# Catch-up blocks for joining user tiles: block schedule, bias ring and staging, and the order of the bias broadcast on the tensor engine

A Trainium2 kernel in raw Bass, reviewed for correctness before it was run.

## The reference

~~~python
import numpy as np
import jax
import jax.numpy as jnp
def _softmax(x, axis=-1):
    return jax.nn.softmax(x, axis=axis)
def _gelu(x):
    return jax.nn.gelu(x, approximate=True)
def _silu(x):
    return jax.nn.silu(x)
def _sigmoid(x):
    return jax.nn.sigmoid(x)
def _layernorm(x, axis=-1, eps=1e-05):
    m = jnp.mean(x, axis=axis, keepdims=True)
    v = jnp.var(x, axis=axis, keepdims=True)
    return (x - m) / jnp.sqrt(v + eps)
def _scatter_add(tgt, idx, src, axis=0):
    return tgt.at[idx].add(src)
def _segment_sum(src, seg, n):
    return jax.ops.segment_sum(src, seg, n)
kernel_name = 'mk_rec_standalone_d1_rec_r8_a6f00c'
def setup_inputs(seed: int=0):
    np.random.seed(seed)
    _w = jnp.asarray
    def _rec_inputs():
        import jax
        import jax.numpy as jnp
        _rk = jax.random.key(seed)
        r_sequence_ids = jax.random.randint(jax.random.fold_in(_rk, 1), (1024, 200), 35, 109962, jnp.int32)
        return r_sequence_ids
    r_sequence_ids = _rec_inputs()
    def _L0_rec_setup():
        import jax, jax.numpy as jnp
        import numpy as np
        N_ITEMS = 12500
        HIDDEN = 512
        BATCH = 64
        SEQ = 200
        key = jax.random.key(seed)
        k1, k2, k3 = jax.random.split(key, 3)
        sequence_ids = jax.random.randint(k1, (BATCH, SEQ), 0, 13750, dtype=jnp.int64 if jax.config.jax_enable_x64 else jnp.int32)
        emb_table = jax.random.normal(k2, (N_ITEMS, HIDDEN), dtype=jnp.float32) * 0.02
        proj_w = jax.random.normal(k3, (HIDDEN, N_ITEMS), dtype=jnp.float32) * 0.02
        proj_b = jnp.zeros((N_ITEMS,), dtype=jnp.float32)
        return {'sequence_ids': sequence_ids, 'emb_table': emb_table, 'proj_w': proj_w, 'proj_b': proj_b}
    _L0_rec_all = _L0_rec_setup()
    _L0_rec_in = {k: v for k, v in _L0_rec_all.items() if k in ('emb_table', 'proj_w', 'proj_b')}
    del _L0_rec_all
    return {'r_sequence_ids': r_sequence_ids, 'L0_rec_emb_table': _L0_rec_in['emb_table'], 'L0_rec_proj_w': _L0_rec_in['proj_w'], 'L0_rec_proj_b': _L0_rec_in['proj_b']}
def reference(r_sequence_ids, L0_rec_emb_table, L0_rec_proj_w, L0_rec_proj_b):
    import jax
    import jax.numpy as jnp
    def _L0_rec_ref(sequence_ids, emb_table, proj_w, proj_b):
        import jax, jax.numpy as jnp
        import numpy as np
        N_ITEMS = 12500
        HIDDEN = 512
        BATCH = 64
        SEQ = 200
        valid = sequence_ids < emb_table.shape[0]
        safe_ids = jnp.where(valid, sequence_ids, 0)
        seq_emb = emb_table[safe_ids]
        seq_emb = seq_emb * valid[..., None].astype(seq_emb.dtype)
        denom = jnp.maximum(valid.sum(axis=1, keepdims=True).astype(seq_emb.dtype), 1.0)
        user_repr = seq_emb.sum(axis=1) / denom
        logits = user_repr @ proj_w + proj_b
        return logits
    y = _L0_rec_ref(r_sequence_ids, L0_rec_emb_table, L0_rec_proj_w, L0_rec_proj_b)
    return y
_drawn_inputs = setup_inputs
def setup_inputs(seed=0):
    import zlib
    import numpy as np
    out = dict(_drawn_inputs(seed))
    spreads = {'L0_rec_proj_b': (0.0, 0.1)}
    factors = {'L0_rec_emb_table': 2.918, 'L0_rec_proj_w': 2.914}
    for name, (base, spread) in spreads.items():
        noise = np.random.default_rng([zlib.crc32(name.encode()), seed]).standard_normal(out[name].shape)
        drawn = base * np.exp(spread * noise) if base else spread * noise
        out[name] = jnp.asarray(drawn.astype(out[name].dtype))
    for name, factor in factors.items():
        out[name] = (out[name] * factor).astype(out[name].dtype)
    return out
~~~

## The kernel before

This version passed the check below.

~~~python
import concourse.bass as bass
from concourse import mybir
from contextlib import ExitStack
def mean_embedding_projection(nc, ids, table, proj, bias, out, FAST=36,
                              JOIN=(0, 5, 10, 15, 20, 24, 29, 33)):
    F32, F32R, BF16 = mybir.dt.float32, mybir.dt.float32r, mybir.dt.bfloat16
    I32, U32 = mybir.dt.int32, mybir.dt.uint32
    ALU, ACT, AX = mybir.AluOpType, mybir.ActivationFunctionType, mybir.AxisListType
    P = 128
    USERS, SEQ = ids.shape
    ITEMS, HID = table.shape
    TILES = USERS // P
    K = HID // P
    TOP = 8
    BW = 500
    NB = ITEMS // BW
    CH = 4
    BACK = 2
    TURNS = TOP // BACK
    LISTED = -(-FAST // TOP) * TOP
    PARTS = FAST // CH
    CHUNKS = PARTS * TILES
    SORT_AT = (2, 3, 4, 5, 6)
    CATCH = 0
    BLOCKS = JOIN[-1] - CATCH + NB
    RAW, SPLIT, BIAS, STAGE, ROWS, LISTS = 2, 4, 3, 2, 4, 2
    POOL_TILES = 4
    BANKS = 6
    LEAD_W = SPLIT + RAW - 1
    LEAD_BIAS = 2
    PART_AT = (0, 32, 64)
    BIAS_ROWS = PART_AT[-1] + NB
    LEAD_LOW = SPLIT - 1
    HIGH_AFTER, LOW_AFTER, BIAS_AFTER = (5, 7), (4, 6), (2, 3)
    MORE = -(-(SEQ - FAST) // TOP)
    AGAIN = LISTED - FAST
    KEY_OPS = 4
    SORT_OPS = KEY_OPS + 2 * (LISTED // TOP)
    assert NB <= PART_AT[1] and BIAS_ROWS <= P
    assert len(SORT_AT) == LISTED // TOP and CH == 4 and PARTS >= 3 and NB * BW == ITEMS and PARTS * CH == FAST and TOP % CH == 0 and PARTS * POOL_TILES % ROWS == 0
    assert len(JOIN) == TILES and JOIN[0] == 0 and min(y - x for x, y in zip(JOIN, JOIN[1:])) > CATCH and TILES % POOL_TILES == 0 and POOL_TILES % LISTS == 0
    def tiles(q):
        here = [t for t in range(TILES) if JOIN[t] <= q < (JOIN[t] - CATCH if t else 0) + NB]
        return here[0], len(here)
    items, own = [], []
    for q in range(BLOCKS):
        if q in JOIN[1:]:
            items += [(b, JOIN.index(q), 1) for b in range(q - CATCH, q)]
        own.append(len(items))
        items.append((q, *tiles(q)))
    ITEMS_OF = [range(own[q - 1] + 1 if q else 0, own[q] + 1) for q in range(BLOCKS)]
    def after_item(i):
        return sum(n for _, _, n in items[:i + 1])
    def last_use(b):
        return max((i for i, item in enumerate(items) if item[0] == b), default=-1)
    def freed_by(i, behind):
        return [b for b in range(behind - 1, BLOCKS) if last_use(b - behind) == i]
    most_tiles = max(tiles(q)[1] for q in range(BLOCKS))
    def due(q):
        def step(c):
            t, j = divmod(c, PARTS)
            return max(0, JOIN[t - 1] - 2 - (j + 1) * (JOIN[t - 1] - JOIN[t]) // PARTS)
        return [c for c in range(PARTS, CHUNKS) if step(c) == q]
    assert sorted(sum(map(due, range(BLOCKS)), [])) == list(range(PARTS, CHUNKS))
    def gathered(c):
        return CH * (c // ROWS + 1)
    w_view = proj.rearrange("(k p) n -> p k n", p=P)
    out_view = out.rearrange("(m p) n -> p m n", p=P)
    ids_view = ids.rearrange("(m p) s -> p m s", p=P)
    bias_view = bias.rearrange("(b n) -> b n", n=BW)
    ctx = ExitStack()
    with ctx:
        def sb(name, shape, dt):
            return ctx.enter_context(nc.sbuf_tensor(name, shape, dt))
        def sem(name):
            return ctx.enter_context(nc.semaphore(name))
        ids_sb = sb("ids_sb", [P, TILES, SEQ], I32)
        shift = sb("shift", [P, SEQ], F32)
        key = sb("key", [P, SEQ], F32)
        top = sb("top", [P, LISTED], F32)
        index = sb("index", [P, LISTS, LISTED], U32)
        count = sb("count", [P, TILES], F32)
        count1 = sb("count1", [P, TILES], F32)
        inv_count = sb("inv_count", [P, TILES], F32)
        limit = sb("limit", [P, MORE], I32)
        over = sb("over", [P, TILES, MORE], F32)
        ones = sb("ones", [P, 1], F32)
        zero = sb("zero", [P, 1], F32)
        hit = sb("hit", [1, TILES, MORE], F32)
        rounds_f = sb("rounds_f", [1, 2 * TILES], F32)
        need = sb("need", [1, 2 * TILES], I32)
        rows = sb("rows", [P, ROWS, CH, HID], F32)
        sums = sb("sums", [P, CH, HID], F32)
        total = sb("total", [P, HID], F32)
        mean = sb("mean", [P, HID], F32)
        ident = sb("ident", [P, P], F32)
        mean_hi = sb("mean_hi", [P, TILES, K * P], F32R)
        mean_lo = sb("mean_lo", [P, TILES, K * P], F32R)
        fb_key = sb("fb_key", [P, SEQ + AGAIN], F32)
        fb_top = sb("fb_top", [P, TOP], F32)
        fb_index = sb("fb_index", [P, TOP], U32)
        fb_rows = sb("fb_rows", [P, BACK + 1, HID], F32)
        w_raw = sb("w_raw", [P, RAW, K, BW], F32)
        w_hi = sb("w_hi", [P, SPLIT, K, BW], F32R)
        w_lo = sb("w_lo", [P, SPLIT, K, BW], F32R)
        bias_raw = sb("bias_raw", [BIAS_ROWS, BW], F32)
        bias_parts = sb("bias_parts", [BIAS_ROWS, BW], BF16)
        pick = sb("pick", [BIAS_ROWS, NB], BF16)
        bias_sb = sb("bias_sb", [P, BIAS, BW], F32)
        stage = sb("stage", [P, STAGE, most_tiles, BW], F32)
        valid = stage[:, 0].rearrange("p m n -> p (m n)")[:, 0:TILES * SEQ].rearrange("p (t s) -> p t s", t=TILES)
        acc = ctx.enter_context(nc.psum_tensor("acc", [P, BANKS, 512], F32))
        turned = ctx.enter_context(nc.psum_tensor("turned", [P, K * P], F32))
        overs = turned[0:1]
        spread = ctx.enter_context(nc.psum_tensor("spread", [P, 512], F32))
        s_ids0 = sem("first_ids_loaded")
        s_ids = sem("ids_loaded")
        s_const = sem("constants_set")
        s_ident = sem("identity_built")
        s_sort = sem("sort_steps")
        s_index = sem("index_ready")
        s_count = sem("count_steps")
        s_overs = sem("overs_summed")
        s_need = sem("needs_ready")
        s_zeroed = sem("chunks_zeroed")
        s_rows = [sem(f"rows_gathered{i}") for i in range(ROWS)]
        s_summed = sem("chunks_summed")
        s_folded = sem("sums_folded")
        s_mean = sem("means_ready")
        s_turned = sem("means_turned")
        s_mean_hi = sem("mean_hi_ready")
        s_mean_lo = sem("mean_lo_ready")
        s_fb = [sem(f"branch_steps{t}") for t in range(TILES)]
        s_fb_go = sem("branch_index_ready")
        s_fb_rows = sem("branch_rows_gathered")
        s_pool_passed = sem("pool_passed")
        s_dve_passed = sem("dve_passed")
        s_raw = [sem(f"w_loaded{i}") for i in range(RAW)]
        s_bias_zero = sem("bias_rows_zeroed")
        s_bias_raw = sem("bias_loaded")
        s_bias_hi = sem("bias_high_ready")
        s_bias_parts = sem("bias_split_steps")
        s_pick = sem("pick_steps")
        s_spread = sem("bias_spread")
        s_bias = sem("bias_ready")
        s_w_hi = sem("w_hi_ready")
        s_w_lo = sem("w_lo_ready")
        s_product = sem("products_done")
        s_moved = sem("banks_freed")
        s_stored = [sem(f"stored{i}") for i in range(STAGE)]
        block = ctx.enter_context(nc.Block())
        def further(engine, t):
            return (engine.value_load(need[0:1, bass.ds(t + TILES, 1)], min_val=0, max_val=MORE),
                    engine.value_load(need[0:1, bass.ds(t, 1)], min_val=0, max_val=MORE * TILES))
        @block.sync
        def _(sp):
            def load_w(q):
                if q >= RAW:
                    sp.wait_ge(s_w_lo, q - RAW + 1)
                sp.dma_start(w_raw[:, q % RAW], w_view[:, :, bass.ts(q % NB, BW)]).then_inc(s_raw[q % RAW], 16)
            sp.dma_start(ids_sb[:, 0], ids_view[:, 0]).then_inc(s_ids0, 16)
            sp.dma_start(ids_sb[:, 1:], ids_view[:, 1:]).then_inc(s_ids, 16)
            sp.wait_ge(s_bias_zero, 1)
            for at in PART_AT:
                sp.dma_start(bias_raw[at:at + NB], bias_view).then_inc(s_bias_raw, 16)
            for q in range(LEAD_W):
                load_w(q)
            for i, (q, first, n) in enumerate(items):
                for b in freed_by(i - 1, SPLIT + RAW):
                    load_w(b)
                sp.wait_ge(s_moved, BANKS + after_item(i))
                sp.dma_start(out_view[:, first:first + n, bass.ts(q % NB, BW)],
                             stage[:, i % STAGE, 0:n]).then_inc(s_stored[i % STAGE], 16)
            for i in range(STAGE):
                sp.wait_ge(s_stored[i], 16 * len(range(i, len(items), STAGE)))
        @block.gpsimd
        def _(pool):
            def alone():
                pool.sem_inc(s_pool_passed, 1)
            pool.memset(ident[:], 0.0).then_inc(s_ident, 1)
            pool.wait_ge(s_ident, 1)
            pool.affine_select(out=ident[:], in_=ident[:], compare_op=ALU.not_equal, fill=1.0, base=0,
                               pattern=[[-1, P]], channel_multiplier=1).then_inc(s_ident, 1)
            pool.iota(limit[:], pattern=[[TOP, MORE]], base=FAST, channel_multiplier=0).then_inc(s_ident, 1)
            def gather(dst, column):
                return pool.indirect_dma_start(
                    out=dst, out_offset=None, in_=table,
                    in_offset=bass.IndirectOffsetOnAxis(ap=column, axis=0),
                    bounds_check=ITEMS - 1, oob_is_err=False)
            with pool.Fori(0, TILES // POOL_TILES) as i:
                for tt in range(POOL_TILES):
                    t = POOL_TILES * i + tt
                    for j in range(PARTS):
                        buf = (PARTS * tt + j) % ROWS
                        if CH * j % TOP == 0:
                            pool.wait_ge(s_index, LISTED // TOP * t + (CH * j // TOP + 1))
                        pool.wait_ge(s_zeroed, PARTS * t + (j + 1))
                        alone()
                        for c in range(CH):
                            gather(rows[:, buf, c, :], index[:, tt % LISTS, CH * j + c:CH * j + c + 1]).then_inc(
                                s_rows[buf], 16)
                    pool.wait_ge(s_need, 1)
                    rounds, rounds_before = further(pool, t)
                    with pool.If(rounds > 0):
                        with pool.Fori(0, rounds) as r:
                            for turn in range(TURNS):
                                pool.wait_ge(s_fb_go, TURNS * (rounds_before + r) + (turn + 1))
                                alone()
                                for c in range(BACK):
                                    gather(fb_rows[:, c, :], fb_index[:, BACK * turn + c:BACK * turn + c + 1]).then_inc(
                                        s_fb_rows, 16)
        @block.scalar
        def _(act):
            def clear(c):
                if c >= ROWS:
                    act.wait_ge(s_summed, c - ROWS + 1)
                nc.scalar.activation(rows[:, c % ROWS].rearrange("p c d -> p (c d)"),
                                     zero[:, 0:1].to_broadcast([P, CH * HID]), ACT.Copy).then_inc(s_zeroed, 1)
            def w_high(q):
                if q >= SPLIT:
                    act.wait_ge(s_product, after_item(last_use(q - SPLIT)))
                act.wait_ge(s_raw[q % RAW], 16 * (q // RAW + 1))
                nc.scalar.activation(w_hi[:, q % SPLIT], w_raw[:, q % RAW], ACT.Copy).then_inc(s_w_hi, 1)
            def mean_high(t):
                act.wait_ge(s_turned, t + 1)
                nc.scalar.activation(mean_hi[:, t], turned[:], ACT.Copy).then_inc(s_mean_hi, 1)
            def bias_copy(q):
                act.wait_ge(s_spread, q + 1)
                if q >= BIAS:
                    act.wait_ge(s_moved, BANKS + after_item(last_use(q - BIAS)))
                nc.scalar.activation(bias_sb[:, q % BIAS], spread[:, 0:BW], ACT.Copy).then_inc(s_bias, 1)
            act.wait_ge(s_const, 1)
            for c in range(ROWS):
                clear(c)
            act.wait_ge(s_bias_raw, 16 * len(PART_AT))
            nc.scalar.activation(bias_parts[:], bias_raw[:], ACT.Copy).then_inc(s_bias_hi, 1)
            for q in range(RAW):
                w_high(q)
            for c in range(PARTS):
                clear(c + ROWS)
                if c in BIAS_AFTER:
                    bias_copy(BIAS_AFTER.index(c))
                if c in HIGH_AFTER:
                    w_high(RAW + HIGH_AFTER.index(c))
            mean_high(0)
            for q in range(BLOCKS):
                if q + LEAD_BIAS < BLOCKS:
                    bias_copy(q + LEAD_BIAS)
                for c in due(q):
                    if c + ROWS < CHUNKS:
                        clear(c + ROWS)
                for i in ITEMS_OF[q]:
                    for b in freed_by(i, SPLIT):
                        w_high(b)
                if q + 2 in JOIN:
                    mean_high(JOIN.index(q + 2))
        @block.vector
        def _(dve):
            def alone():
                dve.sem_inc(s_dve_passed, 1)
            def keys(dst, t, step, at):
                dve.tensor_scalar(shift[:], ids_sb[:, t], 0.0, float(ITEMS), ALU.is_lt, ALU.mult).then_inc(step, 1)
                dve.wait_ge(step, at + 1)
                dve.tensor_tensor(dst, shift[:], ids_sb[:, t], ALU.add).then_inc(step, 1)
                dve.wait_ge(step, at + 2)
                dve.tensor_scalar(dst, dst, 0.0, -1.0, ALU.max, ALU.mult).then_inc(step, 1)
                dve.wait_ge(step, at + 3)
                dve.tensor_scalar(dst, dst, float(ITEMS), 0.0, ALU.add, ALU.max).then_inc(step, 1)
                dve.wait_ge(step, at + 4)
            def sort(t, rounds=range(LISTED // TOP)):
                at = SORT_OPS * t
                if 0 in rounds:
                    keys(key[:], t, s_sort, at)
                for r in rounds:
                    eight = top[:, TOP * r:TOP * (r + 1)]
                    dve.max(eight, key[:]).then_inc(s_sort, 1)
                    dve.wait_ge(s_sort, at + KEY_OPS + 2 * r + 1)
                    dve.tensor_scalar(index[:, t % LISTS, TOP * r:TOP * (r + 1)], eight, -1.0, float(ITEMS),
                                      ALU.mult, ALU.add).then_inc(s_index, 1)
                    dve.match_replace(key[:], eight, key[:], -1.0).then_inc(s_sort, 1)
                    dve.wait_ge(s_sort, at + KEY_OPS + 2 * r + 2)
            def add_further(t):
                rounds, rounds_before = further(dve, t)
                with dve.If(rounds > 0):
                    keys(fb_key[:, 0:SEQ], t, s_fb[t], 0)
                    at = KEY_OPS
                    for r in range(LISTED // TOP):
                        dve.max(fb_top[:], fb_key[:, 0:SEQ]).then_inc(s_fb[t], 1)
                        dve.wait_ge(s_fb[t], at + 2 * r + 1)
                        dve.match_replace(fb_key[:, 0:SEQ], fb_top[:], fb_key[:, 0:SEQ], -1.0).then_inc(s_fb[t], 1)
                        dve.wait_ge(s_fb[t], at + 2 * r + 2)
                    at += 2 * (LISTED // TOP) + 1
                    dve.tensor_copy(fb_key[:, SEQ:], fb_top[:, TOP - AGAIN:]).then_inc(s_fb[t], 1)
                    dve.wait_ge(s_fb[t], at)
                    per_round = 2 * TURNS + 2
                    with dve.Fori(0, rounds) as r:
                        step = per_round * r + at
                        dve.max(fb_top[:], fb_key[:]).then_inc(s_fb[t], 1)
                        dve.wait_ge(s_fb[t], step + 1)
                        alone()
                        dve.match_replace(fb_key[:], fb_top[:], fb_key[:], -1.0).then_inc(s_fb[t], 1)
                        dve.tensor_scalar(fb_index[:], fb_top[:], -1.0, float(ITEMS), ALU.mult, ALU.add)
                        for turn in range(TURNS):
                            dve.memset(fb_rows[:, 0:BACK, :], 0.0).then_inc(s_fb_go, 1)
                            done = TURNS * (rounds_before + r) + (turn + 1)
                            dve.wait_ge(s_fb_rows, 16 * BACK * done)
                            dve.tensor_reduce(fb_rows[:, BACK, :],
                                              fb_rows[:, 0:BACK, :].rearrange("p c d -> p d c"),
                                              AX.X, ALU.add).then_inc(s_fb[t], 1)
                            dve.wait_ge(s_fb[t], step + (2 + 2 * turn + 1))
                            dve.tensor_tensor(sums[:, 0, :], sums[:, 0, :], fb_rows[:, BACK, :], ALU.add).then_inc(s_fb[t], 1)
                            dve.wait_ge(s_fb[t], step + (2 + 2 * turn + 2))
                            alone()
            def add_chunk(c):
                t, j = divmod(c, PARTS)
                if j == 0:
                    return
                if j == 1:
                    dve.wait_ge(s_rows[(c - 1) % ROWS], 16 * gathered(c - 1))
                else:
                    dve.wait_ge(s_summed, c)
                if j == PARTS - 1:
                    add_further(t)
                dve.wait_ge(s_rows[c % ROWS], 16 * gathered(c))
                dve.tensor_tensor(sums[:], rows[:, (c - 1) % ROWS] if j == 1 else sums[:], rows[:, c % ROWS],
                                  ALU.add).then_inc(s_summed, 2 if j == 1 else 1)
                if j == PARTS - 1:
                    half = CH // 2
                    dve.wait_ge(s_summed, c + 1)
                    dve.tensor_tensor(sums[:, 0:half], sums[:, 0:half], sums[:, half:], ALU.add).then_inc(s_folded, 1)
                    dve.wait_ge(s_folded, 2 * t + 1)
                    dve.tensor_tensor(total[:], sums[:, 0], sums[:, 1], ALU.add).then_inc(s_folded, 1)
            def mean_of(t):
                dve.wait_ge(s_folded, 2 * (t + 1))
                dve.tensor_scalar(mean[:], total[:], inv_count[:, t:t + 1], None, ALU.mult).then_inc(s_mean, 1)
            def mean_low(t):
                dve.wait_ge(s_mean_hi, t + 1)
                dve.tensor_tensor(mean_lo[:, t], turned[:], mean_hi[:, t].bitcast(F32), ALU.subtract).then_inc(
                    s_mean_lo, 1)
            def w_low(q):
                dve.wait_ge(s_w_hi, q + 1)
                dve.tensor_tensor(w_lo[:, q % SPLIT], w_raw[:, q % RAW], w_hi[:, q % SPLIT].bitcast(F32),
                                  ALU.subtract).then_inc(s_w_lo, 1)
            def move_out(i):
                q, _, n = items[i]
                dve.wait_ge(s_bias, q + 1)
                if i >= STAGE:
                    dve.wait_ge(s_stored[i % STAGE], 16 * (i // STAGE))
                for m in range(n):
                    r = after_item(i) - n + m
                    dve.wait_ge(s_product, r + 1)
                    dve.tensor_tensor(stage[:, i % STAGE, m], acc[:, r % BANKS, 0:BW],
                                      bias_sb[:, q % BIAS], ALU.add).then_inc(s_moved, 1)
            dve.memset(zero[:], 0.0).then_inc(s_const, 1)
            dve.memset(bias_raw[:], 0.0).then_inc(s_bias_zero, 1)
            dve.memset(ones[:], 1.0).then_inc(s_moved, BANKS)
            dve.wait_ge(s_ids0, 16)
            sort(0)
            dve.wait_ge(s_ids, 16)
            dve.tensor_scalar(valid, ids_sb[:], float(ITEMS), None, ALU.is_lt).then_inc(s_count, 1)
            dve.wait_ge(s_count, 1)
            dve.tensor_reduce(count[:], valid, AX.X, ALU.add).then_inc(s_count, 1)
            dve.wait_ge(s_count, 2)
            dve.wait_ge(s_ident, 3)
            dve.tensor_tensor(over[:], count[:].rearrange("p (t o) -> p t o", o=1).to_broadcast([P, TILES, MORE]),
                              limit[:].rearrange("p (o r) -> p o r", o=1).to_broadcast([P, TILES, MORE]),
                              ALU.is_gt).then_inc(s_count, 1)
            dve.tensor_scalar(count1[:], count[:], 1.0, None, ALU.max).then_inc(s_count, 1)
            dve.wait_ge(s_count, 4)
            dve.reciprocal(inv_count[:], count1[:]).then_inc(s_count, 1)
            dve.wait_ge(s_ident, 2)
            low, lowest = (slice(at, at + NB) for at in PART_AT[1:])
            dve.tensor_tensor(pick[:], ident[0:BIAS_ROWS, 0:NB], ident[0:BIAS_ROWS, low], ALU.add).then_inc(s_pick, 1)
            dve.wait_ge(s_pick, 1)
            dve.tensor_tensor(pick[:], pick[:], ident[0:BIAS_ROWS, lowest], ALU.add).then_inc(s_pick, 1)
            dve.wait_ge(s_bias_hi, 1)
            dve.tensor_tensor(bias_parts[low], bias_raw[low], bias_parts[low], ALU.subtract)
            dve.tensor_tensor(bias_raw[lowest], bias_raw[lowest], bias_parts[lowest], ALU.subtract).then_inc(s_bias_parts, 1)
            dve.wait_ge(s_bias_parts, 1)
            dve.tensor_copy(bias_parts[lowest], bias_raw[lowest]).then_inc(s_bias_parts, 1)
            dve.wait_ge(s_bias_parts, 2)
            dve.tensor_tensor(bias_parts[lowest], bias_raw[lowest], bias_parts[lowest], ALU.subtract).then_inc(
                s_bias_parts, 1)
            for c in range(PARTS):
                add_chunk(c)
                if c == 2:
                    sort(1)
                if c == 3:
                    dve.wait_ge(s_count, 5)
                    dve.wait_ge(s_overs, 1)
                    dve.tensor_scalar(hit[:].rearrange("o t r -> o (t r)"), overs[0:1, 0:TILES * MORE], 1.0, None,
                                      ALU.min).then_inc(s_count, 1)
                    dve.wait_ge(s_count, 6)
                    dve.memset(rounds_f[:, 0:1], 0.0)
                    for t in range(1, TILES):
                        dve.tensor_reduce(rounds_f[:, t:t + 1], hit[:, 0:t].rearrange("o t r -> o (t r)"), AX.X, ALU.add)
                    dve.tensor_reduce(rounds_f[:, TILES:], hit[:], AX.X, ALU.add).then_inc(s_count, 1)
                    dve.wait_ge(s_count, 7)
                    dve.tensor_copy(need[:], rounds_f[:]).then_inc(s_need, 1)
                    dve.wait_ge(s_need, 1)
                if c in LOW_AFTER:
                    w_low(LOW_AFTER.index(c))
            mean_of(0)
            mean_low(0)
            for q in range(len(LOW_AFTER), LEAD_LOW):
                w_low(q)
            for q in range(BLOCKS):
                for c in due(q):
                    add_chunk(c)
                    if c // PARTS + 1 < TILES:
                        sort(c // PARTS + 1, [r for r in range(LISTED // TOP) if c % PARTS == SORT_AT[r]])
                if q + 2 in JOIN:
                    mean_of(JOIN.index(q + 2))
                for i in ITEMS_OF[q]:
                    for b in freed_by(i - 1, SPLIT):
                        w_low(b)
                    move_out(i)
                if q + 2 in JOIN:
                    mean_low(JOIN.index(q + 2))
        @block.tensor
        def _(pe):
            def turn(t):
                pe.wait_ge(s_mean, t + 1)
                if t:
                    pe.wait_ge(s_mean_lo, t)
                for k in range(K):
                    last = nc.tensor.transpose(turned[:, k * P:(k + 1) * P], mean[:, k * P:(k + 1) * P], ident[:])
                last.then_inc(s_turned, 1)
            def spread_bias(q, j):
                if q:
                    pe.wait_ge(s_bias, j + q)
                block = (j + q) % NB
                nc.tensor.matmul(spread[:, 0:BW], pick[:, bass.ds(block, 1)].to_broadcast([BIAS_ROWS, P]), bias_parts[:],
                                 start=True, stop=True).then_inc(s_spread, 1)
            def products(i, j):
                q, first, n = items[i]
                if i == own[q] and q + LEAD_BIAS < BLOCKS:
                    spread_bias(q + LEAD_BIAS, j)
                pe.wait_ge(s_w_lo, j + (q + 1))
                buf = (j + q) % SPLIT
                for m in range(n):
                    r = j * n + (after_item(i) - n + m)
                    pe.wait_ge(s_moved, r + 1)
                    bank = acc[:, bass.ds(r % BANKS, 1), 0:BW].rearrange("p o n -> p (o n)")
                    for k in range(K):
                        hi, lo = (x[:, first + m, k * P:(k + 1) * P] for x in (mean_hi, mean_lo))
                        high, low = (x[:, bass.ds(buf, 1), k].rearrange("p o n -> p (o n)") for x in (w_hi, w_lo))
                        nc.tensor.matmul(bank, hi, high, start=k == 0, stop=False)
                        nc.tensor.matmul(bank, hi, low, start=False, stop=False)
                        last = nc.tensor.matmul(bank, lo, high, start=False, stop=k == K - 1)
                    last.then_inc(s_product, 1)
            pe.wait_ge(s_count, 3)
            pe.wait_ge(s_moved, BANKS)
            nc.tensor.matmul(overs[0:1, 0:TILES * MORE], ones[:], over[:].rearrange("p t r -> p (t r)"),
                             start=True, stop=True).then_inc(s_overs, 1)
            pe.wait_ge(s_pick, 2)
            pe.wait_ge(s_bias_parts, 3)
            for q in range(LEAD_BIAS):
                spread_bias(q, 0)
            pe.wait_ge(s_ident, 2)
            turn(0)
            q = 0
            while q < BLOCKS:
                first, n = tiles(q)
                pe.wait_ge(s_mean_lo, first + n)
                if q + 1 in JOIN:
                    turn(JOIN.index(q + 1))
                for i in ITEMS_OF[q][:-1]:
                    products(i, 0)
                run = 1
                while q + run < BLOCKS and tiles(q + run) == (first, n) and q + run + 1 not in JOIN \
                        and q + run != BLOCKS - LEAD_BIAS:
                    run += 1
                if run > 1:
                    with pe.Fori(0, run) as j:
                        products(own[q], j)
                else:
                    products(own[q], 0)
                q += run
_INS = ["r_sequence_ids", "L0_rec_emb_table", "L0_rec_proj_w", "L0_rec_proj_b"]
def kernel(**inputs):
    import numpy as _np
    import concourse.bacc as _bacc
    from concourse import mybir as _mybir
    from concourse.bass_utils import run_bass_kernel_spmd as _run
    nc = _bacc.Bacc("TRN2", target_bir_lowering=False, num_devices=1)
    arrays, args = {}, []
    for name in _INS:
        a = _np.ascontiguousarray(inputs[name])
        arrays[f"in_{name}_dram"] = a
        args.append(nc.dram_tensor(f"in_{name}_dram", a.shape, _mybir.dt.from_np(a.dtype), kind="ExternalInput").ap())
    shape = (arrays["in_r_sequence_ids_dram"].shape[0], arrays["in_L0_rec_proj_w_dram"].shape[1])
    args.append(nc.dram_tensor("out_0_dram", shape, _mybir.dt.float32, kind="ExternalOutput").ap())
    mean_embedding_projection(nc, *args)
    r = _run(nc, [arrays], core_ids=[0])
    return r.results[0]["out_0_dram"]
~~~

## The change

A user tile that joins the projection late now first multiplies the two preceding weight blocks, whose splits are still resident, so the whole sweep takes 56 weight blocks in place of 58. The bias ring grows from three to five slots so that the older blocks' biases are still there for the catch-up items. The raw bias rows move into the second staging slot, which is idle at that time, to pay for the larger ring. On a join block the tensor engine issues the bias broadcast ahead of the catch-up products, so the scalar engine can copy it while they run.

~~~diff
--- before.py
+++ after.py
@@ -20,11 +20,11 @@
     LISTED = -(-FAST // TOP) * TOP
     PARTS = FAST // CH
     CHUNKS = PARTS * TILES
     SORT_AT = (2, 3, 4, 5, 6)
-    CATCH = 0
+    CATCH = 2
     BLOCKS = JOIN[-1] - CATCH + NB
-    RAW, SPLIT, BIAS, STAGE, ROWS, LISTS = 2, 4, 3, 2, 4, 2
+    RAW, SPLIT, BIAS, STAGE, ROWS, LISTS = 2, 4, 5, 2, 4, 2
     POOL_TILES = 4
     BANKS = 6
     LEAD_W = SPLIT + RAW - 1
     LEAD_BIAS = 2
@@ -102,14 +102,14 @@
         fb_rows = sb("fb_rows", [P, BACK + 1, HID], F32)
         w_raw = sb("w_raw", [P, RAW, K, BW], F32)
         w_hi = sb("w_hi", [P, SPLIT, K, BW], F32R)
         w_lo = sb("w_lo", [P, SPLIT, K, BW], F32R)
-        bias_raw = sb("bias_raw", [BIAS_ROWS, BW], F32)
         bias_parts = sb("bias_parts", [BIAS_ROWS, BW], BF16)
         pick = sb("pick", [BIAS_ROWS, NB], BF16)
         bias_sb = sb("bias_sb", [P, BIAS, BW], F32)
         stage = sb("stage", [P, STAGE, most_tiles, BW], F32)
         valid = stage[:, 0].rearrange("p m n -> p (m n)")[:, 0:TILES * SEQ].rearrange("p (t s) -> p t s", t=TILES)
+        bias_raw = stage[0:BIAS_ROWS, 1, 0]
         acc = ctx.enter_context(nc.psum_tensor("acc", [P, BANKS, 512], F32))
         turned = ctx.enter_context(nc.psum_tensor("turned", [P, K * P], F32))
         overs = turned[0:1]
         spread = ctx.enter_context(nc.psum_tensor("spread", [P, 512], F32))
@@ -433,9 +433,9 @@
                 nc.tensor.matmul(spread[:, 0:BW], pick[:, bass.ds(block, 1)].to_broadcast([BIAS_ROWS, P]), bias_parts[:],
                                  start=True, stop=True).then_inc(s_spread, 1)
             def products(i, j):
                 q, first, n = items[i]
-                if i == own[q] and q + LEAD_BIAS < BLOCKS:
+                if i == own[q] and len(ITEMS_OF[q]) == 1 and q + LEAD_BIAS < BLOCKS:
                     spread_bias(q + LEAD_BIAS, j)
                 pe.wait_ge(s_w_lo, j + (q + 1))
                 buf = (j + q) % SPLIT
                 for m in range(n):
@@ -464,8 +464,10 @@
                 first, n = tiles(q)
                 pe.wait_ge(s_mean_lo, first + n)
                 if q + 1 in JOIN:
                     turn(JOIN.index(q + 1))
+                if len(ITEMS_OF[q]) > 1:
+                    spread_bias(q + LEAD_BIAS, 0)
                 for i in ITEMS_OF[q][:-1]:
                     products(i, 0)
                 run = 1
                 while q + run < BLOCKS and tiles(q + run) == (first, n) and q + run + 1 not in JOIN \
~~~

## The check

The check is the build for the chip, then a run in the instruction-level simulator with its race detector on. The run must end, and the outputs must be finite and agree with the reference within bounds. The ways it can end:

A. it passes
B. a data race: two accesses to the same memory (SBUF, PSUM or DRAM) that nothing orders, a PSUM bank conflict among them
C. a semaphore race: a wait that different increments can meet, or an increment or clear that is not ordered with a wait and can change what the wait sees
D. deadlock or hang: instructions wait on each other for ever, whether the build finds the cycle, the simulator stops, or the run times out
E. NaN or inf turns up in an output or on the way
F. wrong values: finite, but they differ from the reference by more than the check allows
G. a read of memory that was never written or still holds another tile's data, or an access out of bounds
H. the build refuses the kernel: no space, an operand or instruction that the hardware rules do not allow, or a check of the builder such as low-precision accumulation
I. the chip stops the program with an error

## The review, before the run

**Schedule.** `CATCH = 2` gives BLOCKS = 33 - 2 + 25 = 56. Tile 1 covers blocks 3 to 27, and every later tile likewise covers 25 consecutive blocks, so all residues mod 25 occur once. There are 70 items and 200 products. At q = 5 the items are 5: (3,1,1), 6: (4,1,1) and 7: (5,0,2). The smallest join gap is 4, so the assertion holds, and `most_tiles` stays 6.

**Weight ring.** `last_use` is monotonic: blocks 3, 4, 5 give items 5, 6, 7. `w_high(q)` waits `after_item(last_use(q - SPLIT))`. `w_low` follows through `s_w_hi`, and `load_w` follows through `s_w_lo`. Each block is split exactly once. Safe.

**Bias ring.** `bias_copy(8)` reuses slot 3 only after `after_item(last_use(8 - BIAS))`, which is item 5, the catch-up item for block 3. Safe.

**bias_raw inside stage.** It is `stage[0:BIAS_ROWS, 1, 0]`, while `valid` lies in slot 0, so the two are disjoint. The memset is ordered before the DMAs by `s_bias_zero`. The scalar engine waits 48 on `s_bias_raw`, and the vector engine waits `s_bias_hi`. The first `move_out` into slot 1 waits on `s_product`, and the tensor engine produces nothing until `s_bias_parts` reaches 3. Safe.

**Space.** The tensors add up to about 210,550 bytes per partition. The Trainium skill's "SBUF — State Buffer" page leaves about 208 KiB, or 212,992 bytes. It is tight but fits.

**PSUM banks.** r runs on through catch-up items and through `j * n`, and `s_moved >= r + 1` guards the six banks. Products accumulate per bank with `start=k == 0`. Safe.

**Bias broadcasts: the least trusted place.** Every block needs one increment of `s_spread`, because `bias_copy(q)` waits `s_spread, q + 1`. The loop used to supply it on each trip through `spread_bias(q + LEAD_BIAS, j)` in `products`.

That call is now under `len(ITEMS_OF[q]) == 1`, a Python test evaluated once when the body of `with pe.Fori(0, run) as j` is built, using the q that starts the run. The replacement, `spread_bias(q + LEAD_BIAS, 0)`, runs once outside the loop.

Counting with numbers:
- The lead issues broadcasts 0 and 1.
- The run from q = 0 stops before 4, since 4 + 1 is in JOIN. It has four trips and issues 2 to 5.
- q = 4 is alone and issues 6.
- q = 5 has three items, so the new line issues 7.
- The run from 5 takes blocks 5, 6, 7 and 8, because `tiles` stays (0, 2) and 9 + 1 is in JOIN. Its body contains no broadcast, so 8, 9 and 10 are never issued.

`s_spread` therefore stands at 8. The scalar engine at q = 6 calls `bias_copy(8)` and waits for 9. It never reaches `w_high(10)`.

The vector engine completes item 8. Before `move_out(9)` it calls `w_low(10)` and waits `s_w_hi >= 11`, which never comes. It never reaches `mean_of(2)` at q = 8.

The tensor engine can finish blocks 7 and 8: their splits are ready, and their four products fit in six banks. At q = 9 it enters `turn(2)` and waits `s_mean >= 3`. Even past that, `spread_bias(11, 0)` would wait `s_bias >= 11`, while only 8 copies can occur.

SP waits on `s_moved` or `s_w_lo`, and gpsimd starves behind the vector engine. Nothing breaks the cycle. With `CATCH = 0` every `ITEMS_OF[q]` had length one, so the old code did not have this gap.

**Earlier failures considered.** Up to this point every buffer shared between engines has a wait. No read of unwritten memory or indexing fault was found, and numerics are unchanged.

Chances: A 2%, B 2%, C 1%, D 91%, E 0%, F 1%, G 1%, H 2%, I 0%.

Forecast: D

## The result

The version deadlocked.

~~~text
DeadlockException: Deadlock detected!
simulate(): machine quiescent with 6 timeline(s) still parked — deadlock:
  core 0 I-1422: parked on SemWait { wait: SyncWait { sync_type: semaphore, id: 139, ant_name: Some("bias_spread"), wait_mode: sem_ge_imm, wait_value: Some(9), wait_reg: None }, receive_overhead_ns: 4 }
  core 0 I-2389: parked on SemWait { wait: SyncWait { sync_type: semaphore, id: 141, ant_name: Some("w_hi_ready"), wait_mode: sem_ge_imm, wait_value: Some(11), wait_reg: None }, receive_overhead_ns: 7 }
  core 0 I-2392: parked on DeviceAcquire { device: Engine { engine: DVE, component: WAIT_STAGE }, role: OTHER, parts: DeviceParts { mask: 65535, mode: 0 } }
  core 0 I-4316: parked on SemWait { wait: SyncWait { sync_type: semaphore, id: 116, ant_name: Some("means_ready"), wait_mode: sem_ge_imm, wait_value: Some(3), wait_reg: None }, receive_overhead_ns: 12 }
  core 0 I-954: parked on SemWait { wait: SyncWait { sync_type: semaphore, id: 109, ant_name: Some("chunks_zeroed"), wait_mode: sem_ge_reg, wait_value: None, wait_reg: Some("Pool_tmp_951") }, receive_overhead_ns: 8 }
  core 0 I-99: parked on SemWait { wait: SyncWait { sync_type: semaphore, id: 142, ant_name: Some("w_lo_ready"), wait_mode: sem_ge_imm, wait_value: Some(11), wait_reg: None }, receive_overhead_ns: 0 }
  Core 0: ACT waits for PE, PE waits for DVE, DVE waits for ACT.
  The program has branches, so an instruction said to be still to come may never run.
  Core 0: ACT is stuck at I-1422 (EventSemaphore, just before kernel.py:231): bias_spread (Sem139) is 8 and must be >= 9. PE I-4322 (Matmult, kernel.py:433) would add 1, but comes 5 instructions after I-4316, where PE is stuck; 16 more instructions would add to it.
  Core 0: PE is stuck at I-4316 (EventSemaphore, just before kernel.py:427): means_ready (Sem116) is 2 and must be >= 3. DVE I-2539 (TensorScalarPtr, kernel.py:335) would add 1, but comes 70 instructions after I-2389, where DVE is stuck; 5 more instructions would add to it.
  Core 0: DVE is stuck at I-2389 (TensorTensor, kernel.py:342): w_hi_ready (Sem141) is 10 and must be >= 11. ACT I-1430 (Activation, kernel.py:223) would add 1, but comes 5 instructions after I-1422, where ACT is stuck; 45 more instructions would add to it.
  Core 0: PL is stuck at I-954 (EventSemaphore, just before kernel.py:186): chunks_zeroed (Sem109) is 25 and must be >= 26. ACT I-1425 (Activation, kernel.py:217) would add 1, but comes 2 instructions after I-1422, where ACT is stuck; 46 more instructions would add to it.
[cut]
~~~

## The repair

A later version passed the same check. Against the failing version:

~~~diff
--- before.py
+++ after.py
@@ -470,7 +470,7 @@
                 for i in ITEMS_OF[q][:-1]:
                     products(i, 0)
                 run = 1
-                while q + run < BLOCKS and tiles(q + run) == (first, n) and q + run + 1 not in JOIN \
+                while len(ITEMS_OF[q]) == 1 and q + run < BLOCKS and tiles(q + run) == (first, n) and q + run + 1 not in JOIN \
                         and q + run != BLOCKS - LEAD_BIAS:
                     run += 1
                 if run > 1:
~~~

## Why

**The fault.** `spread_bias` is the only source of `s_spread` increments, one per call, and `bias_copy(q)` waits `act.wait_ge(s_spread, q + 1)`. So every block needs one call.

The change guards the call in `products` with `if i == own[q] and len(ITEMS_OF[q]) == 1`. For a join block it adds `spread_bias(q + LEAD_BIAS, 0)` outside the loop. The run search still lets a join block open a run of several blocks. The body under `with pe.Fori(0, run) as j` is built once, with q fixed at the run's first block. A run opened by a join block therefore has no broadcast on any trip, and the outside call covers one block only.

**The count.**
- The lead issues broadcasts 0 and 1.
- The run over blocks 0 to 3 issues 2 to 5.
- Block 4 issues 6.
- Join block 5 issues 7 outside its loop.
- The run over blocks 5 to 8 issues none, so 8, 9 and 10 never appear.

That makes eight, as in `bias_spread (Sem139) is 8 and must be >= 9`.

**Code order, then the cycle.**
- Scalar engine, q = 6: `bias_copy(8)` comes first and waits for 9. The clears due at q = 6 and `w_high(10)` come after it.
- Vector engine, q = 7: `w_low(10)` comes before `move_out(9)` and waits `s_w_hi` for 11. `mean_of(2)` comes later, at q = 8.
- Tensor engine: the run over blocks 5 to 8 finishes. At q = 9, `turn(2)` waits `s_mean` for 3. The next broadcast, number 11, comes after it.

The scalar engine waits for the tensor engine, which waits for the vector engine, which waits for the scalar engine. The tool prints the same cycle: `ACT waits for PE, PE waits for DVE, DVE waits for ACT`.

Removing the wait in `turn(2)` would not help. `spread_bias(11, 0)` waits `s_bias` for 11, while only eight copies can complete.

The other parked engines are victims. Gpsimd needs `chunks_zeroed` at 26, and that clear sits behind `bias_copy(8)`. The wait for `w_lo_ready` at 11 matches SP's `load_w(12)`, whose threshold is 12 - RAW + 1.

**The repair.** The single changed line adds `len(ITEMS_OF[q]) == 1` to the run search, so a join block always has `run` equal to 1. Block 5 issues broadcast 7 outside and runs alone. The next run opens at block 6, where `len(ITEMS_OF[6])` is 1, so its body keeps the call and issues 8, 9 and 10 over three trips. Blocks 9 and 10 issue 11 and 12.

Each block from 0 to 53 now makes exactly one call, and with the two lead calls that gives 56 for 56 copies. This cures the fault by supplying the missing broadcasts; no wait was loosened.

**Lines without a part in it.** The larger BIAS ring and `bias_raw` in the second staging slot stay unchanged in the later passing version. So does `CATCH = 2`. It makes join blocks carry more than one item, which exposes the mismatch, but it is not itself wrong. Moving the broadcast ahead of the catch-up products also stays.

**Not settled.** The message is cut and does not name the engine of every parked instruction. The output values this version would have given are not shown.

## On a chip

The same hang would be expected on a chip, since the missing broadcasts are absent from the instruction stream and no timing can supply them. This rests on the code's own semaphore counts and on the Trainium skill's "Debugging Trainium Hangs" page, which names unsatisfiable semaphore waits as a cause of hangs; no chip run is shown.

## The review in hindsight

The review chose the right letter and the right cause. The deciding step was treating the new guard as "a Python test evaluated once when the body of `with pe.Fori(0, run) as j` is built" and then counting broadcasts block by block. That gave "`s_spread` therefore stands at 8" against a wait for 9. The predicted waits for `s_w_hi >= 11` and `s_mean >= 3` also match the tool's message.

It also checked whether a later broadcast could free the scalar engine, and closed that route through the `s_bias` wait in `spread_bias(11, 0)`.

One statement is inexact: "gpsimd starves behind the vector engine". The tool shows gpsimd at `chunks_zeroed` 25, needing 26, and those increments come from `clear` on the scalar engine. Counting `due(6)` would have shown that the next clear lies just after `bias_copy(8)`. The forecast does not depend on this.

The doubts it closed about the bias ring, the space and the `bias_raw` overlay are consistent with the later passing run, which kept all three.

## What to carry to other kernels

When a change moves an instruction out of a hardware loop, or guards it with a Python condition, remember that the body is built once, so a Python condition in it has one value for every trip. Recount the increments of its semaphore over every trip against each wait on it, in program order. If one block of a run needs special treatment, check that the grouping condition keeps it out of a loop shared with ordinary blocks.
